# Semaphore baselines for the output path of a batched conv-attention-MoE kernel, with the waits of the first trip recounted

A Trainium2 kernel in raw Bass, reviewed for correctness before it was run.

## The reference

~~~python
import numpy as np
import jax
import jax.numpy as jnp
def _softmax(x, axis=-1):
    return jax.nn.softmax(x, axis=axis)
def _gelu(x):
    return jax.nn.gelu(x, approximate=True)
def _silu(x):
    return jax.nn.silu(x)
def _sigmoid(x):
    return jax.nn.sigmoid(x)
def _layernorm(x, axis=-1, eps=1e-05):
    m = jnp.mean(x, axis=axis, keepdims=True)
    v = jnp.var(x, axis=axis, keepdims=True)
    return (x - m) / jnp.sqrt(v + eps)
def _scatter_add(tgt, idx, src, axis=0):
    return tgt.at[idx].add(src)
def _segment_sum(src, seg, n):
    return jax.ops.segment_sum(src, seg, n)
kernel_name = 'mk_conv_attn_hybrid_d2_conv_nchw512_r2_37b21f'
def setup_inputs(seed: int=0):
    np.random.seed(seed)
    _w = jnp.asarray
    def _rec_inputs():
        import jax
        import jax.numpy as jnp
        _gk = jax.random.key(seed)
        x = -0.000125 + 0.9999 * jax.random.normal(jax.random.fold_in(_gk, 1), (16, 256, 32, 32), jnp.float32)
        return x
    x = _rec_inputs()
    def _L0_conv_setup():
        import jax, jax.numpy as jnp
        import numpy as np
        def conv1x1(x, W, b):
            return jnp.einsum('bchw,oc->bohw', x, W) + b[None, :, None, None]
        key = jax.random.key(seed)
        ks = jax.random.split(key, 10)
        B, C, H, W = (16, 256, 32, 32)
        c = C // 8
        s_in = 1.0 / np.sqrt(C)
        s_c = 1.0 / np.sqrt(c)
        return {'x': jax.random.normal(ks[0], (B, C, H, W), dtype=jnp.float32), 'Wq': jax.random.normal(ks[1], (c, C), dtype=jnp.float32) * s_in, 'bq': jax.random.normal(ks[2], (c,), dtype=jnp.float32) * 0.01, 'Wk': jax.random.normal(ks[3], (c, C), dtype=jnp.float32) * s_in, 'bk': jax.random.normal(ks[4], (c,), dtype=jnp.float32) * 0.01, 'Wv': jax.random.normal(ks[5], (c, C), dtype=jnp.float32) * s_in, 'bv': jax.random.normal(ks[6], (c,), dtype=jnp.float32) * 0.01, 'Wo': jax.random.normal(ks[7], (C, c), dtype=jnp.float32) * s_c, 'bo': jax.random.normal(ks[8], (C,), dtype=jnp.float32) * 0.01, 'gamma': jax.random.uniform(ks[9], (1,), dtype=jnp.float32)}
    _L0_conv_all = _L0_conv_setup()
    _L0_conv_in = {k: v for k, v in _L0_conv_all.items() if k in ('Wq', 'bq', 'Wk', 'bk', 'Wv', 'bv', 'Wo', 'bo', 'gamma')}
    del _L0_conv_all
    def _L1_attn_setup():
        import jax, jax.numpy as jnp
        import numpy as np
        B, S, D = (2, 1024, 256)
        H = 8
        G = 4
        LAMBDA_INIT = 0.2
        EPS = 1e-05
        key = jax.random.key(seed)
        ks = jax.random.split(key, 16)
        n = jax.random.normal
        return {'x': n(ks[0], (B, S, D), jnp.float32), 'K1_w': n(ks[1], (D, D), jnp.float32) * 0.02, 'K1_b': n(ks[2], (D,), jnp.float32) * 0.02, 'Q1_w': n(ks[3], (D, D), jnp.float32) * 0.02, 'K2_w': n(ks[4], (D, D), jnp.float32) * 0.02, 'K2_b': n(ks[5], (D,), jnp.float32) * 0.02, 'Q2_w': n(ks[6], (D, D), jnp.float32) * 0.02, 'V_w': n(ks[7], (D, D), jnp.float32) * 0.02, 'lambda_q1': n(ks[8], (H, 1), jnp.float32), 'lambda_k1': n(ks[9], (H, 1), jnp.float32), 'lambda_q2': n(ks[10], (H, 1), jnp.float32), 'lambda_k2': n(ks[11], (H, 1), jnp.float32), 'gn_w': jnp.ones((D,), jnp.float32), 'gn_b': jnp.zeros((D,), jnp.float32), 'out_w': n(ks[12], (D, D), jnp.float32) * 0.02, 'out_b': n(ks[13], (D,), jnp.float32) * 0.02}
    _L1_attn_all = _L1_attn_setup()
    _L1_attn_in = {k: v for k, v in _L1_attn_all.items() if k in ('K1_w', 'K1_b', 'Q1_w', 'K2_w', 'K2_b', 'Q2_w', 'V_w', 'lambda_q1', 'lambda_k1', 'lambda_q2', 'lambda_k2', 'gn_w', 'gn_b', 'out_w', 'out_b')}
    del _L1_attn_all
    def _L1_ffn_setup():
        import jax, jax.numpy as jnp
        import numpy as np
        B, T, D = (4, 512, 256)
        E, TOP_K, H = (8, 2, 128)
        key = jax.random.key(seed)
        ks = jax.random.split(key, 8)
        s = 0.02
        return {'x': jax.random.normal(ks[0], (B, T, D), dtype=jnp.float32), 'router': jax.random.normal(ks[1], (D, E), dtype=jnp.float32) * s, 'shared_gate': jax.random.normal(ks[2], (D, H), dtype=jnp.float32) * s, 'shared_up': jax.random.normal(ks[3], (D, H), dtype=jnp.float32) * s, 'shared_down': jax.random.normal(ks[4], (H, D), dtype=jnp.float32) * s, 'W_gate': jax.random.normal(ks[5], (E, D, H), dtype=jnp.float32) * s, 'W_up': jax.random.normal(ks[6], (E, D, H), dtype=jnp.float32) * s, 'W_down': jax.random.normal(ks[7], (E, H, D), dtype=jnp.float32) * s}
    _L1_ffn_all = _L1_ffn_setup()
    _L1_ffn_in = {k: v for k, v in _L1_ffn_all.items() if k in ('router', 'shared_gate', 'shared_up', 'shared_down', 'W_gate', 'W_up', 'W_down')}
    del _L1_ffn_all
    return {'x': x, 'L0_conv_Wq': _L0_conv_in['Wq'], 'L0_conv_bq': _L0_conv_in['bq'], 'L0_conv_Wk': _L0_conv_in['Wk'], 'L0_conv_bk': _L0_conv_in['bk'], 'L0_conv_Wv': _L0_conv_in['Wv'], 'L0_conv_bv': _L0_conv_in['bv'], 'L0_conv_Wo': _L0_conv_in['Wo'], 'L0_conv_bo': _L0_conv_in['bo'], 'L0_conv_gamma': _L0_conv_in['gamma'], 'L1_attn_K1_w': _L1_attn_in['K1_w'], 'L1_attn_K1_b': _L1_attn_in['K1_b'], 'L1_attn_Q1_w': _L1_attn_in['Q1_w'], 'L1_attn_K2_w': _L1_attn_in['K2_w'], 'L1_attn_K2_b': _L1_attn_in['K2_b'], 'L1_attn_Q2_w': _L1_attn_in['Q2_w'], 'L1_attn_V_w': _L1_attn_in['V_w'], 'L1_attn_lambda_q1': _L1_attn_in['lambda_q1'], 'L1_attn_lambda_k1': _L1_attn_in['lambda_k1'], 'L1_attn_lambda_q2': _L1_attn_in['lambda_q2'], 'L1_attn_lambda_k2': _L1_attn_in['lambda_k2'], 'L1_attn_gn_w': _L1_attn_in['gn_w'], 'L1_attn_gn_b': _L1_attn_in['gn_b'], 'L1_attn_out_w': _L1_attn_in['out_w'], 'L1_attn_out_b': _L1_attn_in['out_b'], 'L1_ffn_router': _L1_ffn_in['router'], 'L1_ffn_shared_gate': _L1_ffn_in['shared_gate'], 'L1_ffn_shared_up': _L1_ffn_in['shared_up'], 'L1_ffn_shared_down': _L1_ffn_in['shared_down'], 'L1_ffn_W_gate': _L1_ffn_in['W_gate'], 'L1_ffn_W_up': _L1_ffn_in['W_up'], 'L1_ffn_W_down': _L1_ffn_in['W_down']}
def reference(x, L0_conv_Wq, L0_conv_bq, L0_conv_Wk, L0_conv_bk, L0_conv_Wv, L0_conv_bv, L0_conv_Wo, L0_conv_bo, L0_conv_gamma, L1_attn_K1_w, L1_attn_K1_b, L1_attn_Q1_w, L1_attn_K2_w, L1_attn_K2_b, L1_attn_Q2_w, L1_attn_V_w, L1_attn_lambda_q1, L1_attn_lambda_k1, L1_attn_lambda_q2, L1_attn_lambda_k2, L1_attn_gn_w, L1_attn_gn_b, L1_attn_out_w, L1_attn_out_b, L1_ffn_router, L1_ffn_shared_gate, L1_ffn_shared_up, L1_ffn_shared_down, L1_ffn_W_gate, L1_ffn_W_up, L1_ffn_W_down):
    import jax
    import jax.numpy as jnp
    def _L0_conv_ref(x, Wq, bq, Wk, bk, Wv, bv, Wo, bo, gamma):
        import jax, jax.numpy as jnp
        import numpy as np
        def conv1x1(x, W, b):
            return jnp.einsum('bchw,oc->bohw', x, W) + b[None, :, None, None]
        B, C, H, W = x.shape
        c = Wq.shape[0]
        N = H * W
        queries = conv1x1(x, Wq, bq).reshape(B, c, N)
        keys = conv1x1(x, Wk, bk).reshape(B, N, c)
        attn = jax.nn.softmax(jnp.einsum('bcn,bnd->bcd', queries, keys), axis=-1)
        values = conv1x1(x, Wv, bv).reshape(B, c, N)
        out = jnp.einsum('bcd,bdn->bcn', attn, values).reshape(B, c, H, W)
        out = conv1x1(out, Wo, bo)
        return out * gamma + x
    def _L1_attn_ref(x, K1_w, K1_b, Q1_w, K2_w, K2_b, Q2_w, V_w, lambda_q1, lambda_k1, lambda_q2, lambda_k2, gn_w, gn_b, out_w, out_b):
        import jax, jax.numpy as jnp
        import numpy as np
        B, S, D = (2, 1024, 256)
        H = 8
        G = 4
        LAMBDA_INIT = 0.2
        EPS = 1e-05
        b, s, d = x.shape
        hd = d // H
        def heads(t):
            return t.reshape(b, s, H, hd).transpose(0, 2, 1, 3)
        q1 = heads(x @ Q1_w.T)
        k1 = heads(x @ K1_w.T + K1_b)
        q2 = heads(x @ Q2_w.T)
        k2 = heads(x @ K2_w.T + K2_b)
        v = heads(x @ V_w.T)
        scale = hd ** 0.5
        a1 = jax.nn.softmax(jnp.einsum('bhqd,bhkd->bhqk', q1, k1) / scale, axis=-1)
        a2 = jax.nn.softmax(jnp.einsum('bhqd,bhkd->bhqk', q2, k2) / scale, axis=-1)
        lam = jnp.exp(lambda_q1 * lambda_k1) - jnp.exp(lambda_q2 * lambda_k2) + LAMBDA_INIT
        attn = a1 - lam.reshape(1, H, 1, 1) * a2
        o = jnp.einsum('bhqk,bhkd->bhqd', attn, v)
        o = o.transpose(0, 2, 1, 3).reshape(b, s, d)
        xc = o.transpose(0, 2, 1).reshape(b, G, d // G, s)
        mu = xc.mean(axis=(2, 3), keepdims=True)
        var = xc.var(axis=(2, 3), keepdims=True)
        xn = ((xc - mu) * jax.lax.rsqrt(var + EPS)).reshape(b, d, s)
        xn = xn * gn_w[None, :, None] + gn_b[None, :, None]
        y = xn.transpose(0, 2, 1) @ out_w.T + out_b
        return y
    def _L1_ffn_ref(x, router, shared_gate, shared_up, shared_down, W_gate, W_up, W_down):
        import jax, jax.numpy as jnp
        import numpy as np
        B, T, D = (4, 512, 256)
        E, TOP_K, H = (8, 2, 128)
        b, t, d = x.shape
        n = b * t
        x_flat = x.reshape(n, d)
        shared_out = jax.nn.silu(x_flat @ shared_gate) * (x_flat @ shared_up) @ shared_down
        probs = jax.nn.softmax(x_flat @ router, axis=-1)
        topk_scores, topk_idx = jax.lax.top_k(probs, TOP_K)
        combine = jnp.zeros((n, E), dtype=x.dtype)
        combine = combine.at[jnp.arange(n)[:, None], topk_idx].set(topk_scores)
        gate = jax.nn.silu(jnp.einsum('nd,edh->enh', x_flat, W_gate))
        up = jnp.einsum('nd,edh->enh', x_flat, W_up)
        y = jnp.einsum('enh,ehd->end', gate * up, W_down)
        routed_out = jnp.einsum('ne,end->nd', combine, y)
        return (shared_out + routed_out).reshape(b, t, d)
    def _gn(v, G=32, eps=1e-05):
        B_, C_, H_, W_ = v.shape
        g = v.reshape(B_, G, C_ // G, H_, W_)
        m = jnp.mean(g, axis=(2, 3, 4), keepdims=True)
        s = jnp.var(g, axis=(2, 3, 4), keepdims=True)
        return ((g - m) / jnp.sqrt(s + eps)).reshape(v.shape)
    def _ln_c(v, eps=1e-06):
        m = jnp.mean(v, axis=1, keepdims=True)
        s = jnp.var(v, axis=1, keepdims=True)
        return (v - m) / jnp.sqrt(s + eps)
    def _ln_t(v, eps=1e-05):
        m = jnp.mean(v, axis=-1, keepdims=True)
        s = jnp.var(v, axis=-1, keepdims=True)
        return (v - m) / jnp.sqrt(s + eps)
    def _to_tokens(v):
        B_, C_, H_, W_ = v.shape
        return v.reshape(B_, C_, H_ * W_).transpose(0, 2, 1)
    def _from_tokens(t, like):
        B_, C_, H_, W_ = like.shape
        return t.transpose(0, 2, 1).reshape(B_, C_, H_, W_)
    x = _L0_conv_ref(x, L0_conv_Wq, L0_conv_bq, L0_conv_Wk, L0_conv_bk, L0_conv_Wv, L0_conv_bv, L0_conv_Wo, L0_conv_bo, L0_conv_gamma)
    t = _to_tokens(x)
    t = t + _L1_attn_ref(_ln_t(t), L1_attn_K1_w, L1_attn_K1_b, L1_attn_Q1_w, L1_attn_K2_w, L1_attn_K2_b, L1_attn_Q2_w, L1_attn_V_w, L1_attn_lambda_q1, L1_attn_lambda_k1, L1_attn_lambda_q2, L1_attn_lambda_k2, L1_attn_gn_w, L1_attn_gn_b, L1_attn_out_w, L1_attn_out_b)
    t = t + _L1_ffn_ref(_ln_t(t), L1_ffn_router, L1_ffn_shared_gate, L1_ffn_shared_up, L1_ffn_shared_down, L1_ffn_W_gate, L1_ffn_W_up, L1_ffn_W_down)
    x = _from_tokens(t, x)
    return x
_drawn_inputs = setup_inputs
def setup_inputs(seed=0):
    import zlib
    import numpy as np
    out = dict(_drawn_inputs(seed))
    spreads = {'L1_attn_gn_w': (1.0, 0.2), 'L1_attn_gn_b': (0.0, 0.318)}
    factors = {'L0_conv_bq': 2.896,
     'L0_conv_bk': 8.0,
     'L1_attn_K1_b': 8.0,
     'L1_attn_K2_b': 8.0,
     'L1_attn_out_b': 3.146,
     'L1_ffn_router': 8.0,
     'L1_ffn_shared_gate': 5.525,
     'L1_ffn_shared_up': 5.416,
     'L1_ffn_shared_down': 5.456,
     'L1_ffn_W_gate': 8.0,
     'L1_ffn_W_up': 8.0,
     'L1_ffn_W_down': 8.0}
    for name, (base, spread) in spreads.items():
        noise = np.random.default_rng([zlib.crc32(name.encode()), seed]).standard_normal(out[name].shape)
        drawn = base * np.exp(spread * noise) if base else spread * noise
        out[name] = jnp.asarray(drawn.astype(out[name].dtype))
    for name, factor in factors.items():
        out[name] = (out[name] * factor).astype(out[name].dtype)
    return out
~~~

## The kernel before

This version passed the check below.

Parts that the change does not touch are left out, as marked.

~~~python
from contextlib import ExitStack
import numpy as np
import concourse.bass as bass
from concourse import mybir
F32 = mybir.dt.float32
F32R = mybir.dt.float32r
ACT = mybir.ActivationFunctionType
ALU = mybir.AluOpType
AX = mybir.AxisListType
P = 128
B, C, N = 16, 256, 1024
CT = C // P
NT = N // P
HALF = 512
NH = N // HALF
CR = 32
NJ = N // CR // 4
HEADS, HD = 8, 32
UNITS = 2 * HEADS
SCALE = float(HD) ** -0.5
E, HID = 8, 128
NE = E + 1
CQ = 256
AUX = 96
KS = AUX + 2
NST, NP = 3, 3
LN_EPS = 1e-5
W_QK = 0
W_V = W_QK + 4 * CT * C
W_O = W_V + CT * C
W_GU = W_O + CT * C
W_R = W_GU + NE * 2 * CT * HID
W_SEL = W_R + CT * E
W_SPLIT = W_SEL + E * P
F_QKV = 0
F_DOWN = F_QKV + CT * 3 * CR
F_WO = F_DOWN + NE * C
F_ID = F_WO + C
F_BLK = F_ID + P
F_IDX = F_BLK + P
F_VEC = F_IDX + NT * E
(V_BK, V_BV, V_BO, V_GAM, V_K1B, V_K2B, V_GNW, V_GNB, V_OUTB, V_LAM, V_BQ) = (
    0, 1, 2, 4, 5, 7, 9, 11, 13, 15, 47)
F_ALL = F_VEC + V_BQ + CR
FRONT = (2, 1, 2, 1, 2, 0, 0, 0)
T_AT = 6
PROJ_STEP = UNITS // 2 - 2
def ring_order():
    order = [("proj", t) for t in range(4)]
    order += [("score", 0, q) for q in range(NT)] + [("turn", 0)]
    for u in range(UNITS):
        if u == PROJ_STEP:
            order += [("proj", 4 + t) for t in range(4)]
        q = 0
        for kt in range(NT):
            if u + 1 < UNITS:
                order += [("score", u + 1, q + i) for i in range(FRONT[kt])]
                q += FRONT[kt]
# ... lines 59 to 61 left out
RING = ring_order()
RING_AT = {item: n for n, item in enumerate(RING)}
SLOT_USES = [len(range(s, UNITS, NST)) for s in range(NST)]
STACK_DMAS, AUX_DMAS = 5, 2
DVE_STEPS = 125
def build(nc, x, w_split, w_full, out):
    ctx = ExitStack()
    with ctx:
        def sb(name, shape, dt=F32):
            return ctx.enter_context(nc.sbuf_tensor(name, shape, dt))
        def sem(name):
            return ctx.enter_context(nc.semaphore(name))
# ... lines 74 to 108 left out
        ps = ctx.enter_context(nc.psum_tensor("psum", [P, 8, HALF], F32))
# ... lines 110 to 117 left out
        sel_in, filled = sem("selectors_in"), sem("constants_filled")
        x_in, x_used, y_out = sem("x_in"), sem("x_used"), sem("y_out")
        step = sem("dve_step")
        c_full, c_ready, c_max, c_exp = sem("conv_filled"), sem("conv_ready"), sem("conv_max"), sem("conv_exp")
# ... lines 122 to 129 left out
        st_full, p_ready, pv_done = sem("st_filled"), sem("probs_ready"), sem("pv_done")
        o_free, oh_ready = sem("o_free"), sem("o_head_ready")
        o_in = [sem(f"o_in{s}") for s in range(2)]
        g_stat, g_full, g_var, g_sd = sem("gn_stat"), sem("gn_filled"), sem("gn_var"), sem("gn_sd")
# ... lines 134 to 136 left out
        cb_full, cb_hi, cb_lo = sem("combine_filled"), sem("combine_hi"), sem("combine_lo")
        f_full, f_th, f_hid, f_down, f_out = (
            sem("ffn_filled"), sem("ffn_tanh"), sem("ffn_hidden"), sem("ffn_down"), sem("ffn_out"))
        block = ctx.enter_context(nc.Block())
        @block.sync
        def _(sp):
            sp.dma_start(wf[:, :], w_full).then_inc(full_in, 16)
            sp.dma_start(flat[:, 0:W_SEL], w_split[:, 0:W_SEL]).then_inc(raw_in, 16)
            sp.dma_start(res[:, 0, :], w_split[:, W_SEL:W_SPLIT]).then_inc(sel_in, 16)
            sp.dma_start(xin[:, :, :], x[0].rearrange("(t p) n -> p t n", p=P)).then_inc(x_in, 16)
            def batch(b, more):
                def load_stack(u):
                    if u % 8 == 0:
                        sp.wait_ge(ring_free, b * len(RING) + RING_AT["proj", 4 * (u // 8) + 3] + 1)
                    elif u >= NST:
                        sp.wait_ge(pv_done, b * UNITS * NT + (u - NST + 1) * NT)
                    s, rows, m = u % NST, slice(HD * (u // 2 % 4), HD * (u // 2 % 4) + HD), u % 2
                    st = stack[:, s, :, :].bitcast(F32)
# ... lines 155 to 159 left out
                    for dst, src in parts:
                        sp.dma_start(dst, src).then_inc(stack_in[s], 16)
                def load_aux(u):
                    sp.wait_ge(ring_free, b * len(RING) + RING_AT["turn", u] + 1)
                    for part in range(2):
                        sp.dma_start(stack[AUX + part:AUX + part + 1, u % NST, 0, :].bitcast(F32)
                                     .rearrange("p (t n) -> p t n", t=NT),
                                     mrow[:, u % 2, part, :].bitcast(F32)).then_inc(aux_in[u % NST], 16)
                def save_head(h):
                    sp.wait_ge(oh_ready, b * HEADS + h + 1)
                    for c in range(4):
                        sp.dma_start(ocm[HD * (h % 4):HD * (h % 4) + HD, h // 4, c * CQ:(c + 1) * CQ],
                                     oh[HD * c:HD * c + HD, h % 2, :]).then_inc(o_in[h % 2], 16)
                if more:
                    sp.wait_ge(x_used, b * 4 + 4)
                    sp.dma_start(xin[:, :, :], x[b + 1].rearrange("(t p) n -> p t n", p=P)).then_inc(x_in, 16)
                load_stack(0)
                load_stack(1)
                load_aux(0)
                load_stack(2)
                for u in range(UNITS):
                    if u + 1 < UNITS:
                        load_aux(u + 1)
                    if u % 2 == 0 and u:
                        save_head(u // 2 - 1)
                    if u + NST < UNITS:
                        load_stack(u + NST)
                save_head(HEADS - 1)
                for half in range(NH):
                    sp.wait_ge(f_out, b * NH * CT + CT * (half + 1))
                    cols = slice(half * HALF, (half + 1) * HALF)
                    sp.dma_start(out[b].rearrange("(t p) n -> p t n", p=P)[:, :, cols],
                                 res[:, :, cols]).then_inc(y_out, 16)
            with sp.Fori(0, B - 1) as b:
                batch(b, True)
            batch(B - 1, False)
            sp.wait_ge(y_out, B * NH * 16)
        @block.gpsimd
        def _(pool):
            nc.gpsimd.memset(ones[:, :], 1.0).then_inc(filled, 1)
            pool.wait_ge(filled, 1)
            nc.gpsimd.memset(stack[AUX:P, :, 1, :].bitcast(F32), 1.0).then_inc(filled, 1)
            pool.wait_ge(filled, 2)
            nc.gpsimd.memset(comb_t[:, :].bitcast(F32), 0.0).then_inc(filled, 1)
        @block.scalar
        def _(act):
            act.wait_ge(raw_in, 16)
            nc.scalar.activation(wh[:, 0:W_SEL], flat[:, 0:W_SEL], ACT.Copy).then_inc(setup, 1)
            act.wait_ge(sel_in, 16)
            nc.scalar.activation(wh[:, W_SEL:W_SPLIT], res[:, 0, :], ACT.Copy).then_inc(setup, 1)
            act.wait_ge(full_in, 16)
            act.wait_ge(setup_step, 2)
            nc.scalar.activation(small[:, 16:32], small[:, 0:16], ACT.Exp).then_inc(setup_step, 1)
            with act.Fori(0, B) as b:
                act.wait_ge(c_max, b + 1)
                nc.scalar.activation(at_sb[:, 0, :], ps[0:CR, 4, 0:CR], ACT.Exp, bias=small[0:CR, 32:33],
                                     accum_out=small[0:CR, 33:34]).then_inc(c_exp, 1)
                def layer_norm(i):
                    act.wait_ge(t_var, b * 2 + i + 1)
                    nc.scalar.activation(small[:, 64:72], small[:, 56:64], ACT.Sqrt).then_inc(t_sd, 1)
                    act.wait_ge(t_rs, b * 2 + i + 1)
                    for k in range(2):
                        for tt in (2 * k, 2 * k + 1):
                            last = nc.scalar.activation(
                                xt[:, tt, :], ps[:, 4 + k, (tt % 2) * C:(tt % 2 + 1) * C], ACT.Identity,
# ... lines 225 to 252 left out
                project(0)
                for u in range(UNITS):
                    if u == PROJ_STEP:
                        project(1)
                    for kt in range(NT):
                        k = u * NT + kt
                        if k >= NP:
                            act.wait_ge(pv_done, b * UNITS * NT + k - NP + 1)
                        for half in range(2):
                            act.wait_ge(st_full, b * 2 * UNITS * NT + 2 * k + half + 1)
                            nc.scalar.activation(probs[:, k % NP, half * HALF:(half + 1) * HALF],
                                                 ps[:, 4 + half, :], ACT.Exp).then_inc(p_ready, 1)
                act.wait_ge(g_var, b + 1)
                nc.scalar.activation(small[:, 104:106], small[:, 102:104], ACT.Sqrt).then_inc(g_sd, 1)
# ... lines 267 to 270 left out
                act.wait_ge(r_z, b + 1)
                nc.scalar.activation(route[:, 1, :], route[:, 0, :], ACT.Exp).then_inc(r_exp, 1)
                for i in range(NH * NE):
                    if i == 1:
                        act.wait_ge(cb_full, b + 1)
                        nc.scalar.activation(comb_t[0:E, :], ps[0:E, 6:8, :].rearrange("p h n -> p (h n)"),
                                             ACT.Copy).then_inc(cb_hi, 1)
                    act.wait_ge(f_full, b * NH * NE + i + 1)
                    if i >= 2:
                        act.wait_ge(f_hid, b * NH * NE + i - 1)
                    nc.scalar.activation(th[:, i % 2, :], ps[:, 2 + 3 * (i % 2), :], ACT.Tanh,
                                         scale=0.5).then_inc(f_th, 1)
        @block.vector
        def _(dve):
            v = nc.vector
            dve.wait_ge(full_in, 16)
            lam = wf[:, F_VEC + V_LAM:F_VEC + V_LAM + 32].rearrange("p (m a h) -> p m a h", m=2, a=2)
            for m in range(2):
                v.tensor_tensor(small[:, 8 * m:8 * m + 8], lam[:, m, 0, :], lam[:, m, 1, :],
                                ALU.mult).then_inc(setup_step, 1)
            v.tensor_scalar(gbo[:, :], vec(V_BO, 2), vec(V_GAM), None, ALU.mult).then_inc(setup, 1)
            dve.wait_ge(setup_step, 3)
            v.tensor_tensor(small[:, 40:48], small[:, 24:32], small[:, 16:24], ALU.subtract).then_inc(setup_step, 1)
            dve.wait_ge(setup_step, 4)
            v.tensor_scalar(nlam[:, :], small[:, 40:48], -0.2, None, ALU.add).then_inc(setup, 1)
            dve.wait_ge(setup, 4)
            v.tensor_tensor(wl[:, :], flat[:, 0:W_SEL], wh[:, 0:W_SEL], ALU.subtract).then_inc(setup, 1)
            dve.wait_ge(setup, 5)
            with dve.Fori(0, B) as b:
                taken = [0]
                def link(ins):
                    taken[0] += 1
                    ins.then_inc(step, 1)
                    dve.wait_ge(step, b * DVE_STEPS + taken[0])
                dve.wait_ge(c_full, b * 7 + 1)
                v.tensor_tensor(qt_sb, ps[:, 0, 0:NJ * CR].rearrange("p (j c) -> p j c", j=NJ),
                                vec(V_BQ, CR).unsqueeze(1).broadcast_to([P, NJ, CR]), ALU.add)
                v.tensor_scalar(k4_sb, ps[:, 1, 0:NJ * CR].rearrange("p (j c) -> p j c", j=NJ),
                                vec(V_BK), None, ALU.add)
                v.tensor_scalar(v_sb, ps[0:CR, 2:4, :].rearrange("p h n -> p (h n)"),
                                vec(V_BV, rows=CR), None, ALU.add).then_inc(c_ready, 1)
                dve.wait_ge(c_full, b * 7 + 2)
                v.tensor_reduce(small[0:CR, 32:33], ps[0:CR, 4, 0:CR], AX.X, ALU.max, negate=True).then_inc(c_max, 1)
                dve.wait_ge(c_exp, b + 1)
                link(v.reciprocal(small[0:CR, 34:35], small[0:CR, 33:34]))
                v.tensor_scalar(at_sb[:, 1:5, :], at_sb[:, 0:1, :].broadcast_to([CR, 4, CR]), small[0:CR, 34:35],
                                None, ALU.mult).then_inc(c_ready, 1)
                dve.wait_ge(c_full, b * 7 + 3)
                v.tensor_scalar(a2_sb, ps[0:CR, 5, 0:C], vec(V_GAM, rows=CR), None, ALU.mult).then_inc(c_ready, 1)
                dve.wait_ge(y_out, b * NH * 16)
                for k in range(4):
                    t, cols = k // 2, slice((k % 2) * HALF, (k % 2 + 1) * HALF)
                    dve.wait_ge(c_full, b * 7 + 4 + k)
                    v.scalar_tensor_tensor(res[:, t, cols], ps[:, k, :], gbo[:, t:t + 1], xin[:, t, cols],
                                           ALU.add, ALU.add).then_inc(x_used, 1)
                def layer_norm(i):
                    for k in range(4):
                        dve.wait_ge(t_full, b * 8 + 4 * i + k + 1)
                        for tt in (2 * k, 2 * k + 1):
                            v.bn_stats(small[:, 112 + 6 * (tt % 8):118 + 6 * (tt % 8)],
                                       ps[:, 4 + k, (tt % 2) * C:(tt % 2 + 1) * C]).then_inc(step, 1)
                            taken[0] += 1
                    dve.wait_ge(step, b * DVE_STEPS + taken[0])
                    even, odd = small[:, 113:160:6], small[:, 116:160:6]
                    link(v.tensor_tensor(small[:, 40:48], even, odd, ALU.add))
                    v.tensor_tensor(small[:, 48:56], small[:, 114:160:6], small[:, 117:160:6],
                                    ALU.add).then_inc(step, 1)
                    taken[0] += 1
                    link(v.tensor_tensor(small[:, 88:96], even, odd, ALU.subtract))
                    link(v.scalar_tensor_tensor(small[:, 88:96], small[:, 88:96], 0.25, small[:, 88:96],
                                                ALU.mult, ALU.mult))
                    link(v.tensor_scalar(small[:, 48:56], small[:, 48:56], 1.0 / C, LN_EPS, ALU.mult, ALU.add))
                    v.tensor_tensor(small[:, 56:64], small[:, 48:56], small[:, 88:96], ALU.add).then_inc(t_var, 1)
                    dve.wait_ge(t_sd, b * 2 + i + 1)
                    link(v.reciprocal(small[:, 72:80], small[:, 64:72]))
                    v.scalar_tensor_tensor(small[:, 80:88], small[:, 40:48], -0.5, small[:, 72:80],
                                           ALU.mult, ALU.mult).then_inc(t_rs, 1)
                    dve.wait_ge(t_rs, b * 2 + i + 1)
# ... lines 349 to 361 left out
                    n = RING_AT[item]
                    dve.wait_ge(ring_full, b * len(RING) + n + 1)
                    flat_in = wide(n % 2).rearrange("p h n -> p (h n)")
                    if item[0] == "proj":
                        t = item[1] % 4
                        dve.wait_ge(proj_hi, b * 8 + item[1] + 1)
                        dst, hi = stage[:, 1, t, :].bitcast(F32R), stage[:, 0, t, :]
                        bias = vec((V_K1B, V_K2B)[t // 2] + item[1] // 4)
                        v.scalar_tensor_tensor(dst, flat_in, SCALE if t % 2 == 0 else bias, hi,
                                               ALU.mult if t % 2 == 0 else ALU.add,
                                               ALU.subtract).then_inc(ring_free, 1)
                    elif item[0] == "score":
                        _, u, q = item
                        v.tensor_reduce(nm[:, u % 2, q:q + 1], flat_in, AX.X, ALU.max,
                                        negate=True).then_inc(ring_free, 1)
                    else:
                        u = item[1]
                        if u >= 2:
                            s = (u - 2) % NST
                            dve.wait_ge(aux_in[s], (b * SLOT_USES[s] + (u - 2) // NST + 1) * AUX_DMAS * 16)
                        rows = ps[0:NT, 2 * (n % 2), 0:P]
                        link(v.tensor_copy(mrow[:, u % 2, 0, :], rows))
                        v.tensor_tensor(mrow[:, u % 2, 1, :], rows, mrow[:, u % 2, 0, :],
                                        ALU.subtract).then_inc(ring_free, 1)
                def head_out(u):
                    h = u // 2
                    dve.wait_ge(pv_done, b * UNITS * NT + (u + 1) * NT)
                    bank = 6 + u % 2
                    dve.wait_ge(o_free, b * UNITS + u)
                    link(v.reciprocal(rec[:, :], ps[:, bank, CQ:2 * CQ]))
                    if u % 2 == 0:
                        if h >= 2:
                            dve.wait_ge(o_in[h % 2], (b * (HEADS // 2) + h // 2) * 4 * 16)
                        v.tensor_tensor(oh[:, h % 2, :], ps[:, bank, 0:CQ], rec[:, :], ALU.mult).then_inc(o_free, 1)
                    else:
                        v.scalar_tensor_tensor(ot[:, :], ps[:, bank, 0:CQ], nlam[:, h:h + 1], rec[:, :],
                                               ALU.mult, ALU.mult).then_inc(o_free, 1)
                        dve.wait_ge(o_free, b * UNITS + u + 1)
                        v.tensor_tensor(oh[:, h % 2, :], oh[:, h % 2, :], ot[:, :], ALU.add).then_inc(oh_ready, 1)
                for item in RING[:RING_AT["turn", 0] + 1]:
                    ring_step(item)
                for u in range(UNITS):
                    if u == PROJ_STEP:
                        for t in range(4):
                            ring_step(("proj", 4 + t))
                    if u + 1 < UNITS:
                        for q in range(3):
                            ring_step(("score", u + 1, q))
                    if u:
                        head_out(u - 1)
                    if u + 1 < UNITS:
                        for q in range(3, NT):
                            ring_step(("score", u + 1, q))
                        ring_step(("turn", u + 1))
                head_out(UNITS - 1)
                for s in range(2):
                    dve.wait_ge(o_in[s], (b + 1) * (HEADS // 2) * 4 * 16)
                for t in range(CT):
                    for half in range(NH):
                        v.bn_stats(small[:, 112 + 12 * t + 6 * half:118 + 12 * t + 6 * half],
                                   ocm[:, t, half * HALF:(half + 1) * HALF]).then_inc(step, 1)
                        taken[0] += 1
                dve.wait_ge(step, b * DVE_STEPS + taken[0])
# ... lines 425 to 460 left out
                lg = ps[:, 0, 0:NT * E].rearrange("p (t e) -> p t e", t=NT)
                link(v.tensor_reduce(small[:, 0:8], lg, AX.X, ALU.max, negate=True))
                v.tensor_tensor(r3(0), lg, wide8(0), ALU.add).then_inc(r_z, 1)
                dve.wait_ge(r_exp, b + 1)
                link(v.tensor_reduce(small[:, 0:8], r3(1), AX.X, ALU.add))
                link(v.reciprocal(small[:, 8:16], small[:, 0:8]))
                link(v.tensor_tensor(r3(0), r3(1), wide8(8), ALU.mult))
                idx = wf[:, F_IDX:F_IDX + NT * E].rearrange("p (t e) -> p t e", t=NT)
                source = 0
                for rank in range(2):
                    link(v.tensor_reduce(small[:, 0:8], r3(source), AX.X, ALU.max))
                    link(v.tensor_tensor(r3(1), r3(source), wide8(0), ALU.is_equal))
                    link(v.tensor_tensor(r3(1), r3(1), idx, ALU.mult))
                    link(v.tensor_reduce(small[:, 8:16], r3(1), AX.X, ALU.max))
                    link(v.tensor_tensor(r3(2 + rank), r3(1), wide8(8), ALU.is_equal))
                    if rank == 0:
                        link(v.scalar_tensor_tensor(r3(4), r3(2), -2.0, r3(0), ALU.mult, ALU.add))
                        source = 4
                link(v.tensor_tensor(r3(2), r3(2), r3(3), ALU.add))
                v.tensor_tensor(r3(5), r3(2), r3(0), ALU.mult).then_inc(r_comb, 1)
                for i in range(NH * NE):
                    half, e = divmod(i, NE)
                    if i == 1:
                        dve.wait_ge(cb_hi, b + 1)
                        v.tensor_tensor(comb_t[32:32 + E, :], ps[0:E, 6:8, :].rearrange("p h n -> p (h n)"),
                                        comb_t[0:E, :], ALU.subtract).then_inc(cb_lo, 1)
                    bank = 2 + 3 * (i % 2)
                    dve.wait_ge(f_th, b * NH * NE + i + 1)
                    dve.wait_ge(f_hid, b * NH * NE + i)
                    link(v.scalar_tensor_tensor(gu, th[:, i % 2, :], 1.0, ps[:, bank, :], ALU.add, ALU.mult))
                    if i >= 2:
                        dve.wait_ge(f_down, b * NH * NE + i - 1)
                    if e == 0:
                        v.scalar_tensor_tensor(hid[:, i % 2, :], gu, 0.5, ps[:, bank + 1, :],
                                               ALU.mult, ALU.mult).then_inc(f_hid, 1)
                    else:
                        link(v.tensor_tensor(guu, gu, ps[:, bank + 1, :], ALU.mult))
                        v.tensor_tensor(hid[:, i % 2, :], guu, ps[:, bank + 2, :], ALU.mult).then_inc(f_hid, 1)
                    if e == NE - 1:
                        dve.wait_ge(f_down, b * NH * NE + i + 1)
                        for t in range(CT):
                            cols = slice(half * HALF, (half + 1) * HALF)
                            v.tensor_tensor(res[:, t, cols], ps[:, t, :], res[:, t, cols],
                                            ALU.add).then_inc(f_out, 1)
                assert taken[0] == DVE_STEPS, taken[0]
        @block.tensor
        def _(pe):
            mm = nc.tensor.matmul
            def split_mm(dst, w, wn, act_cols, first=True, last=True):
                n, ins = 0, None
                for kt in range(CT):
                    for wt, xx in ((wh, xh), (wl, xh), (wh, xl)):
                        ins = mm(dst, wt[:, w + kt * wn[0]:w + kt * wn[0] + wn[1]], xx[:, kt, act_cols],
                                 start=(first and n == 0), stop=(last and n == 3 * CT - 1))
                        n += 1
                return ins
            pe.wait_ge(full_in, 16)
            pe.wait_ge(setup, 5)
            pe.wait_ge(filled, 3)
            with pe.Fori(0, B) as b:
                pe.wait_ge(x_in, b * 16 + 16)
                pe.wait_ge(f_out, b * NH * CT)
                xq = xin[:, :, :].rearrange("p t (c j q) -> p t j q c", c=CR, j=NJ)
                xk = xin[:, :, :].rearrange("p t (j q d) -> p t q j d", q=4, d=CR)
                wq = wf[:, F_QKV:F_QKV + CT * 3 * CR].rearrange("p (t w c) -> p t w c", t=CT, w=3)
                for j in range(NJ):
                    for kt in range(CT):
                        for q in range(4):
                            mm(ps[CR * q:CR * q + CR, 0, j * CR:(j + 1) * CR], xq[:, kt, j, q, :], wq[:, kt, 0, :],
                               start=(kt == 0), stop=(kt == CT - 1))
                for q in range(4):
                    for kt in range(CT):
                        mm(ps[CR * q:CR * q + CR, 1, 0:NJ * CR], wq[:, kt, 1, :], xk[:, kt, q, :, :],
                           start=(kt == 0), stop=(kt == CT - 1))
                for half in range(NH):
                    for kt in range(CT):
                        last = mm(ps[0:CR, 2 + half, :], wq[:, kt, 2, :],
                                  xin[:, kt, half * HALF:(half + 1) * HALF], start=(kt == 0), stop=(kt == CT - 1))
                last.then_inc(c_full, 1)
                pe.wait_ge(c_ready, b * 3 + 1)
                for j in range(NJ):
                    last = mm(ps[0:CR, 4, 0:CR], qt_sb[:, j, :], k4_sb[:, j, :], start=(j == 0), stop=(j == NJ - 1))
                last.then_inc(c_full, 1)
                pe.wait_ge(c_ready, b * 3 + 2)
                mm(ps[:, 5, 0:C], at_sb[:, 1:5, :].rearrange("p a c -> p (a c)"), wf[0:CR, F_WO:F_WO + C], start=True, stop=True).then_inc(c_full, 1)
                pe.wait_ge(c_ready, b * 3 + 3)
                for k in range(4):
                    mm(ps[:, k, :], a2_sb[:, (k // 2) * P:(k // 2 + 1) * P], v_sb[:, (k % 2) * HALF:(k % 2 + 1) * HALF],
                       start=True, stop=True).then_inc(c_full, 1)
                def layer_norm(i):
                    if i == 0:
                        pe.wait_ge(x_used, b * 4 + 4)
                    else:
                        pe.wait_ge(y1_ready, b * 4 + 4)
                    for tt in range(NT):
                        for ct in range(CT):
                            last = nc.tensor.transpose(ps[:, 4 + tt // 2, (tt % 2) * C + ct * P:(tt % 2) * C + ct * P + P],
                                                       res[:, ct, tt * P:(tt + 1) * P], ident())
                        if tt % 2:
                            last.then_inc(t_full, 1)
                    pe.wait_ge(n_act, b * 4 + 2 * i + 2)
                    pe.wait_ge(n_dve, b * 4 + 2 * i + 2)
                    for k in range(4):
                        for q in range(4):
# ... lines 565 to 567 left out
                        last.then_inc(back_full, 1)
                    pe.wait_ge(back_lo, b * 8 + 4 * i + 4)
                layer_norm(0)
                for tt in range(NT):
# ... lines 572 to 579 left out
                def ring_step(item):
                    n = RING_AT[item]
                    if n >= 2:
                        pe.wait_ge(ring_free, b * len(RING) + n - 1)
                    slot = wide(n % 2)
                    if item[0] == "proj":
                        g, t = divmod(item[1], 4)
                        for half in range(NH):
                            last = split_mm(slot[:, half, :], W_QK + t * CT * C + g * P, (C, P),
                                            slice(half * HALF, (half + 1) * HALF))
                    elif item[0] == "score":
                        _, u, q = item
                        s = u % NST
                        if q == 0:
                            pe.wait_ge(stack_in[s], (b * SLOT_USES[s] + u // NST + 1) * STACK_DMAS * 16)
                        for half in range(NH):
                            last = mm(slot[:, half, :], stack[0:AUX, s, 0, q * P:(q + 1) * P],
                                      stack[0:AUX, s, 1, half * HALF:(half + 1) * HALF], start=True, stop=True)
                    else:
                        u = item[1]
                        pe.wait_ge(ring_free, b * len(RING) + RING_AT["score", u, NT - 1] + 1)
                        last = nc.tensor.transpose(slot[0:NT, 0, 0:P], nm[:, u % 2, :], ident())
                    last.then_inc(ring_full, 1)
                def weighted(u, kt):
                    h, k, bank = u // 2, u * NT + kt, 6 + u % 2
                    pe.wait_ge(p_ready, b * 2 * UNITS * NT + 2 * k + 2)
                    if kt == 0 and u >= 2:
                        pe.wait_ge(o_free, b * UNITS + u - 1)
                    for part in range(2):
                        for c in range(4):
# ... lines 610 to 614 left out
                for item in RING[:RING_AT["turn", 0] + 1]:
                    ring_step(item)
                pe.wait_ge(v_ready, b * 4 + 4)
                for u in range(UNITS):
                    if u == PROJ_STEP:
                        for t in range(4):
                            ring_step(("proj", 4 + t))
                    s = u % NST
                    pe.wait_ge(aux_in[s], (b * SLOT_USES[s] + u // NST + 1) * AUX_DMAS * 16)
                    q = 0
                    for kt in range(NT):
                        k = u * NT + kt
                        for half in range(NH):
                            if k >= 1:
                                pe.wait_ge(p_ready, b * 2 * UNITS * NT + 2 * k + half - 1)
                            mm(ps[:, 4 + half, :], stack[0:KS, s, 1, kt * P:(kt + 1) * P],
                               stack[0:KS, s, 0, half * HALF:(half + 1) * HALF], start=True,
                               stop=True).then_inc(st_full, 1)
                        if u + 1 < UNITS:
                            for _ in range(FRONT[kt]):
                                ring_step(("score", u + 1, q))
                                q += 1
                        if k >= 1:
                            weighted(*divmod(k - 1, NT))
                        if u + 1 < UNITS and kt == T_AT:
                            ring_step(("turn", u + 1))
                weighted(UNITS - 1, NT - 1)
                pe.wait_ge(g_stat, b + 1)
                mm(ps[:, 0, 0:4], wf[:, F_BLK:F_BLK + P], small[:, 92:96], start=True, stop=True).then_inc(g_full, 1)
                pe.wait_ge(on_lo, b * CT + CT)
                for k in range(4):
                    split_mm(ps[:, k, :], W_O + (k // 2) * P, (C, P),
                             slice((k % 2) * HALF, (k % 2 + 1) * HALF)).then_inc(y1_full, 1)
                layer_norm(1)
                for tt in range(NT):
                    n = 0
                    for kt in range(CT):
                        for xx, wt in ((xh, wh), (xh, wl), (xl, wh)):
                            last = mm(ps[:, 0, tt * E:(tt + 1) * E], xx[:, kt, tt * P:(tt + 1) * P],
                                      wt[:, W_R + kt * E:W_R + (kt + 1) * E], start=(n == 0), stop=(n == 5))
                            n += 1
                last.then_inc(r_full, 1)
                def down(i):
                    half, e = divmod(i, NE)
                    pe.wait_ge(f_hid, b * NH * NE + i + 1)
                    if e == 0 and half:
                        pe.wait_ge(f_out, b * NH * CT + CT * half)
                    for t in range(CT):
                        last = mm(ps[:, t, :], wf[:, F_DOWN + e * C + t * P:F_DOWN + e * C + (t + 1) * P],
                                  hid[:, i % 2, :], start=(e == 0), stop=(e == NE - 1))
                    last.then_inc(f_down, 1)
                for i in range(NH * NE):
                    half, e = divmod(i, NE)
                    cols = slice(half * HALF, (half + 1) * HALF)
                    if i == 1:
                        pe.wait_ge(r_comb, b + 1)
                        for tt in range(NT):
                            last = nc.tensor.transpose(ps[0:E, 6 + tt // 4, (tt % 4) * P:(tt % 4 + 1) * P],
                                                       route[:, 5, tt * E:(tt + 1) * E], ident())
                        last.then_inc(cb_full, 1)
                        pe.wait_ge(cb_lo, b + 1)
                    if i >= 2:
                        pe.wait_ge(f_hid, b * NH * NE + i - 1)
                    bank = 2 + 3 * (i % 2)
                    for part in range(2):
                        last = split_mm(ps[:, bank + part, :], W_GU + (2 * e + part) * CT * HID, (HID, HID), cols)
                    if e:
                        last = mm(ps[:, bank + 2, :], wh[:, W_SEL + (e - 1) * P:W_SEL + e * P], comb_t[:, cols],
                                  start=True, stop=True)
                    last.then_inc(f_full, 1)
                    if i:
                        down(i - 1)
                down(NH * NE - 1)
def kernel(**inputs):
    import concourse.bacc as bacc
# ... lines 690 to 713 left out
    idx = np.tile(E - np.arange(E, dtype=np.float32), (P, NT))
    full = [by_rows(qkv), a[L2 + "shared_down"]] + [a[L2 + "W_down"][e] for e in range(E)]
    full += [pad(a[L0 + "Wo"].T), np.eye(P, dtype=np.float32), blk, idx]
    full += [np.tile(a[L0 + "bk"], 4)[:, None], pad(a[L0 + "bv"][:, None]), column(a[L0 + "bo"]),
# ... lines 718 to 724 left out
    args = [nc.dram_tensor(k, w.shape, mybir.dt.from_np(w.dtype), kind="ExternalInput").ap()
            for k, w in arrays.items()]
    out = nc.dram_tensor("y_dram", (B, C, N), F32, kind="ExternalOutput").ap()
# ... lines 728 to 731 left out
~~~

## The change

The change removes every wait whose threshold is zero on the first trip of the batch loop. Two small Vector memsets before the loop credit `f_out` and `y_out` with one batch's worth of increments, and all waits on those two semaphores move up by the same amount. For `o_free` and `f_hid`, the wait at the first unit or first expert of a batch is skipped, since earlier waits on the Vector engine already give that order. The arithmetic and data movement of each batch stay as they were.

~~~diff
--- before.py
+++ after.py
@@ -185,16 +185,16 @@
                     if u + NST < UNITS:
                         load_stack(u + NST)
                 save_head(HEADS - 1)
                 for half in range(NH):
-                    sp.wait_ge(f_out, b * NH * CT + CT * (half + 1))
+                    sp.wait_ge(f_out, b * NH * CT + NH * CT + CT * (half + 1))
                     cols = slice(half * HALF, (half + 1) * HALF)
                     sp.dma_start(out[b].rearrange("(t p) n -> p t n", p=P)[:, :, cols],
                                  res[:, :, cols]).then_inc(y_out, 16)
             with sp.Fori(0, B - 1) as b:
                 batch(b, True)
             batch(B - 1, False)
-            sp.wait_ge(y_out, B * NH * 16)
+            sp.wait_ge(y_out, (B + 1) * NH * 16)
         @block.gpsimd
         def _(pool):
             nc.gpsimd.memset(ones[:, :], 1.0).then_inc(filled, 1)
             pool.wait_ge(filled, 1)
@@ -295,8 +295,10 @@
             v.tensor_scalar(nlam[:, :], small[:, 40:48], -0.2, None, ALU.add).then_inc(setup, 1)
             dve.wait_ge(setup, 4)
             v.tensor_tensor(wl[:, :], flat[:, 0:W_SEL], wh[:, 0:W_SEL], ALU.subtract).then_inc(setup, 1)
             dve.wait_ge(setup, 5)
+            v.memset(small[:, 0:1], 0.0).then_inc(f_out, NH * CT)
+            v.memset(small[:, 1:2], 0.0).then_inc(y_out, NH * 16)
             with dve.Fori(0, B) as b:
                 taken = [0]
                 def link(ins):
                     taken[0] += 1
@@ -316,9 +318,9 @@
                 v.tensor_scalar(at_sb[:, 1:5, :], at_sb[:, 0:1, :].broadcast_to([CR, 4, CR]), small[0:CR, 34:35],
                                 None, ALU.mult).then_inc(c_ready, 1)
                 dve.wait_ge(c_full, b * 7 + 3)
                 v.tensor_scalar(a2_sb, ps[0:CR, 5, 0:C], vec(V_GAM, rows=CR), None, ALU.mult).then_inc(c_ready, 1)
-                dve.wait_ge(y_out, b * NH * 16)
+                dve.wait_ge(y_out, b * NH * 16 + NH * 16)
                 for k in range(4):
                     t, cols = k // 2, slice((k % 2) * HALF, (k % 2 + 1) * HALF)
                     dve.wait_ge(c_full, b * 7 + 4 + k)
                     v.scalar_tensor_tensor(res[:, t, cols], ps[:, k, :], gbo[:, t:t + 1], xin[:, t, cols],
@@ -386,9 +388,10 @@
                 def head_out(u):
                     h = u // 2
                     dve.wait_ge(pv_done, b * UNITS * NT + (u + 1) * NT)
                     bank = 6 + u % 2
-                    dve.wait_ge(o_free, b * UNITS + u)
+                    if u:
+                        dve.wait_ge(o_free, b * UNITS + u)
                     link(v.reciprocal(rec[:, :], ps[:, bank, CQ:2 * CQ]))
                     if u % 2 == 0:
                         if h >= 2:
                             dve.wait_ge(o_in[h % 2], (b * (HEADS // 2) + h // 2) * 4 * 16)
@@ -485,9 +488,10 @@
                         v.tensor_tensor(comb_t[32:32 + E, :], ps[0:E, 6:8, :].rearrange("p h n -> p (h n)"),
                                         comb_t[0:E, :], ALU.subtract).then_inc(cb_lo, 1)
                     bank = 2 + 3 * (i % 2)
                     dve.wait_ge(f_th, b * NH * NE + i + 1)
-                    dve.wait_ge(f_hid, b * NH * NE + i)
+                    if i:
+                        dve.wait_ge(f_hid, b * NH * NE + i)
                     link(v.scalar_tensor_tensor(gu, th[:, i % 2, :], 1.0, ps[:, bank, :], ALU.add, ALU.mult))
                     if i >= 2:
                         dve.wait_ge(f_down, b * NH * NE + i - 1)
                     if e == 0:
@@ -518,9 +522,9 @@
             pe.wait_ge(setup, 5)
             pe.wait_ge(filled, 3)
             with pe.Fori(0, B) as b:
                 pe.wait_ge(x_in, b * 16 + 16)
-                pe.wait_ge(f_out, b * NH * CT)
+                pe.wait_ge(f_out, b * NH * CT + NH * CT)
                 xq = xin[:, :, :].rearrange("p t (c j q) -> p t j q c", c=CR, j=NJ)
                 xk = xin[:, :, :].rearrange("p t (j q d) -> p t q j d", q=4, d=CR)
                 wq = wf[:, F_QKV:F_QKV + CT * 3 * CR].rearrange("p (t w c) -> p t w c", t=CT, w=3)
                 for j in range(NJ):
@@ -657,9 +661,9 @@
                 def down(i):
                     half, e = divmod(i, NE)
                     pe.wait_ge(f_hid, b * NH * NE + i + 1)
                     if e == 0 and half:
-                        pe.wait_ge(f_out, b * NH * CT + CT * half)
+                        pe.wait_ge(f_out, b * NH * CT + NH * CT + CT * half)
                     for t in range(CT):
                         last = mm(ps[:, t, :], wf[:, F_DOWN + e * C + t * P:F_DOWN + e * C + (t + 1) * P],
                                   hid[:, i % 2, :], start=(e == 0), stop=(e == NE - 1))
                     last.then_inc(f_down, 1)
~~~

## The check

The check is the build for the chip, then a run in the instruction-level simulator with its race detector on. The run must end, and the outputs must be finite and agree with the reference within bounds. The ways it can end:

A. it passes
B. a data race: two accesses to the same memory (SBUF, PSUM or DRAM) that nothing orders, a PSUM bank conflict among them
C. a semaphore race: a wait that different increments can meet, or an increment or clear that is not ordered with a wait and can change what the wait sees
D. deadlock or hang: instructions wait on each other for ever, whether the build finds the cycle, the simulator stops, or the run times out
E. NaN or inf turns up in an output or on the way
F. wrong values: finite, but they differ from the reference by more than the check allows
G. a read of memory that was never written or still holds another tile's data, or an access out of bounds
H. the build refuses the kernel: no space, an operand or instruction that the hardware rules do not allow, or a check of the builder such as low-precision accumulation
I. the chip stops the program with an error

## The review, before the run

**`f_out` counts.** `NH * CT` is 4. The memset credits 4 once, and each batch adds 4 through the `res` adds.
- PE at the top of trip b waits for `b*4 + 4`. That is 4 at b=0, met only by the memset, and 8 at b=1, met by the memset plus all of batch 0.
- SP waits for `b*4 + 4 + 2*(half+1)`, which is 6 and 8 in batch 0. These are the values after the first and second pair of `res` writes.
- `down` with half=1 waits for `b*4 + 6`, the end of half 0.
- All increments come from Vector. Every `f_out` wait shown is shifted. An unshifted wait in the omitted lines would be wrong, but nothing visible suggests one.

**`y_out` counts.** The memset gives 32 and each batch gives two DMAs of 16.
- Vector waits for `b*32 + 32`: 32 at b=0, then 64 after both stores of batch 0.
- The last SP wait is 17*32 = 544, and the total is 32 + 16*32 = 544.
- The two sources cannot be confused. The first store needs `f_out >= 6`, which needs `res` adds that Vector issues after passing `y_out >= 32`. The memset increment therefore precedes every DMA increment.

**Deadlock.** The memsets depend only on `setup >= 5`, which does not involve PE. PE's new first wait of 4 follows its own `setup` wait. Vector's first `y_out` wait is met by its own earlier memset. No cycle appears.

**Memory touched by the memsets.** `small[:, 0:2]` held lambda products.
- ACT reads `small[:, 0:16]` in the Exp that raises `setup_step` to 3. Vector passed `dve.wait_ge(setup_step, 3)` earlier, which also covers its own two product writes.
- The later difference reads columns 16:32 only, so nothing still needs columns 0 and 1.
- The next visible writer is the router's `v.tensor_reduce(small[:, 0:8], ...)`. Column 1 is ordered by Vector's `y_out` wait. Column 0 is ordered through PE's `f_out` wait and then `c_full`.

**Dropped `o_free` wait at u=0.** It protected `rec` and `ot` from the previous batch's unit 15. That unit is odd, and its `head_out` runs `dve.wait_ge(o_free, b * UNITS + u + 1)`, which is `b*16 + 16`. Vector has already observed the same count, so the dropped wait was redundant.

**Dropped `f_hid` wait at i=0.** It protected `gu` and `guu` from the last expert of the previous batch. At i=17, `e == NE - 1`, and Vector waits for `f_down >= b*18 + 18`. PE's `down(17)` first waits for `f_hid >= b*18 + 18`. The order holds transitively.

**Buffers in flight.** `res` is rewritten only after `y_out` shows both stores of the previous batch complete, and `xin` handling is unchanged. PSUM banks 0 to 3 are reused at the top of a trip only after all `f_out` increments of the previous batch.

**Numerics and uninitialised reads.** No computed value changes, and no read is added.

**Least trusted place.** The two memset increments, `.then_inc(f_out, NH * CT)` and `.then_inc(y_out, NH * 16)`, deserve the least trust.
- All other visible compute increments are 1, and these are 4 and 32. The Trainium skill's Quick Reference says compute semaphores increment by 1.
- The Trainium skill's page "DMA: Bandwidth & Descriptors" advises a dedicated DMA semaphore that is zero at first DMA use. Here `y_out` is at 32 by then.
- A builder check or a strict semaphore rule could object. By value and order the scheme is sound, and `setup` already mixes increments from two engines. No shown rule makes the build reject a larger compute increment.

Chances: A 70%, B 4%, C 7%, D 3%, E 1%, F 2%, G 1%, H 10%, I 2%.

Forecast: A

## The result

The version passed the check.

## Which parts matter

Each of these was run through the same check:

- the change without its part at lines 189 to 189 (from `sp.wait_ge(f_out, b * NH * CT + CT * (half + 1))`) of the kernel before: failed with a data race ("RaceCondition: Single-core race (core 0) / WRITE(residual) without proper synchronization with prior op READ(residual) that updates y_out to 48, but this WRITE only waited on y_out >= 32. The prior op is SDMA packets on HWDGE queue of SP (qSPDynamicHW) engines 0,1,2,3,4,5,6,7,8,9,10,11,12,13,14,15 (#149 on engine 0). / Prior Instruction I-350 :  SP DMACopy out=[dt.float32@y_dram_set:R[SP_tmp_348][[1024, 128], [131072, 2], [1, 512]], R64[SP_bcreg1_lo:SP_bcreg1_hi]] in=[dt.float32@residual_set:[[2048, 128], [1024, 2], [1, 512]], R64[SP_bcreg1_lo:SP_bcreg1_")
- the change without its part at lines 299 to 320 (from `with dve.Fori(0, B) as b:`) of the kernel before: deadlocked ("DeadlockException: Deadlock detected! / simulate(): machine quiescent with 45 timeline(s) still parked — deadlock: /   core 0 I-2236: parked on SemWait { wait: SyncWait { sync_type: semaphore, id: 110, ant_name: Some("conv_filled"), wait_mode: sem_ge_reg, wait_value: None, wait_reg: Some("DVE_tmp_2233") }, receive_overhead_ns: 7 }")
- the change without its part at lines 522 to 661 (from `pe.wait_ge(f_out, b * NH * CT)`) of the kernel before: failed with a data race ("PsumBankConflict: PSUM bank conflict (core 0): PE WRITE(psum) and the earlier DVE READ(psum) both use PSUM bank 0, partitions 0-31, and nothing orders them: the earlier instruction is DVE instruction #373 and engine PE is only synchronized with DVE instructions through #372. Two engines may not access one 2048-byte PSUM bank within the same 32-partition quadrant at the same time, reads included and whether or not their bytes overlap (here partitions 0-127 on DVE and 0-31 on PE): the bank is one single-ported RAM per partition and the hardware does not ar")

## Why

The version holds because the extra credit is given exactly once and every shown wait on the two credited semaphores moves by the same amount. Three runs with a part left out each break a different side of that bargain.

**The credit itself.** `v.memset(small[:, 0:1], 0.0).then_inc(f_out, NH * CT)` gives 4 and the next memset gives `y_out` 32, both before Vector's `Fori`. In code order, PE at the top of a trip stands at `pe.wait_ge(f_out, b * NH * CT + NH * CT)`, before the matmuls that raise `c_full`. Vector in the same trip stands at `dve.wait_ge(c_full, b * 7 + 1)`, before any `f_out` increment. Without the memsets, PE needs 4 from Vector, and Vector needs the first `c_full` from PE. The run without lines 299 to 320 deadlocked with Vector parked on `conv_filled`, as this predicts. That run also put back Vector's old `y_out` wait, which stands later in the trip. The printed text shows only that one of the 45 parked timelines.

**SP's store of `res`.** The new wait asks for 6 and 8 in batch 0. The old thresholds, 2 and 4, are already met by the credit of 4. After `save_head(HEADS - 1)`, SP would then store `res` before the batch has finished with it. The run without line 189 shows this. The store "updates y_out to 48", which is 32 plus 16, so it is batch 0's first store. The conflicting write had waited only for `y_out >= 32`, Vector's batch-0 threshold. The text does not say which instruction made that write, and it may stand in omitted lines.

**PE's reuse of banks 0 to 3.** In trip b the wait needs `b*4 + 4`, which is the `res` adds of all earlier batches plus the credit. Unshifted, trip 1 asks for 4, which the memset alone meets. PE may then write bank 0 while Vector still reads `ps[:, t, :]` for the closing adds. The run without lines 522 to 661 reported a PSUM conflict on bank 0, with PE on partitions 0-31 and Vector on 0-127. Those partitions fit the query matmul `ps[CR * q:CR * q + CR, 0, ...]` at q=0, not `down`, which writes all partitions. This makes the top-of-trip wait the likely cause, but that run reverted both PE waits together. The wait inside `down` also looks covered by `pe.wait_ge(f_hid, b * NH * NE + i + 1)`: at i=9 that increment comes after half 0's adds in Vector's order. Reverting it alone was not run.

**`y_out` on Vector and at the end.** The total is 32 + 16*32 = 544, which is the final threshold. Left unshifted, Vector's wait at b=1 would be 32, met by the memset, and `res` could be overwritten under the stores. The old final wait of 512 would be met one batch short. Neither was run with the credit in place; the run without lines 299 to 320 put back Vector's old wait, but dropped the memsets with it.

**The two skipped waits.** At u=0, `rec` was last read by the previous batch's unit 15, and its `dve.wait_ge(o_free, b * UNITS + u + 1)` already covers that read with the same count as the skipped wait. The last read of `ot` comes after that wait and raises `oh_ready`, so neither wait covers it; `ot` is not written again until u=1, and the change does not alter its ordering. At i=0, `gu` and `guu` are covered by the previous `dve.wait_ge(f_down, ...)` at `e == NE - 1`, since `down(17)` first waits for that batch's full `f_hid` count. No run restores these waits, so they are supported by reading and by the pass only. Where `gu` and `guu` lie is not visible.

**The scratch columns.** `small[:, 0:2]` is read by the setup Exp, which Vector has already awaited with `dve.wait_ge(setup_step, 3)`.

## On a chip

The pass leaves open whether the chip treats compute increments of 4 and 32 as the simulator does: the Trainium skill's Quick Reference gives compute semaphores an increment of 1. The DMA page named in the review also asks that a DMA semaphore be zero at its first DMA use, while `y_out` stands at 32 by then. No run on a chip is shown.

## The review in hindsight

The forecast was right. The deciding step was counting both semaphores against each wait: "4 at b=0, met only by the memset, and 8 at b=1", and "17*32 = 544, and the total is 32 + 16*32 = 544". The three runs with a part left out support the `f_out` side of this count: the credit, SP's store and PE's two waits taken together. No run puts back the old `y_out` thresholds with the credit in place.

The argument that "The memset increment therefore precedes every DMA increment" closed the question of two engines incrementing `y_out`. It rests on the store needing `f_out >= 6`, and on the adds coming after Vector's `y_out` wait.

The two skipped waits were worked out by naming the earlier wait that already covers each one. The counts hold on reading and by the pass, though no run restores these waits. The review's remark that the `o_free` wait protected `ot` is too broad, since the last read of `ot` is counted by `oh_ready`.

The place named as least trusted, the increments of 4 and 32, was accepted by the build and the simulator. The doubt was fair on the skill's rules and remains open for the chip. No real flaw is found.

## What to carry to other kernels

When a semaphore is given a starting credit, list every wait on it on every engine and shift each one. A wait left behind can be met one batch early and become a race, as the SP and PE runs show. A shifted wait without the credit can become a deadlock, as the run without the memsets shows.

When a wait is dropped, name the other wait that already proves the same count, and check for each buffer whether its last access comes before or after the increment that is counted. Check also whether the increment sizes fit the skill's rule for compute semaphores, since a simulator pass does not settle that for a chip.
